# A change to a kernel

A Trainium2 kernel in Tile for eight cores. Each change is traced through the code before it is run; then its result is given, and at the end why.

## The reference

~~~python
import numpy as np
import jax
import jax.numpy as jnp
def _softmax(x, axis=-1):
    return jax.nn.softmax(x, axis=axis)
def _gelu(x):
    return jax.nn.gelu(x, approximate=True)
def _silu(x):
    return jax.nn.silu(x)
def _sigmoid(x):
    return jax.nn.sigmoid(x)
def _layernorm(x, axis=-1, eps=1e-5):
    m = jnp.mean(x, axis=axis, keepdims=True)
    v = jnp.var(x, axis=axis, keepdims=True)
    return (x - m) / jnp.sqrt(v + eps)
def _scatter_add(tgt, idx, src, axis=0):
    return tgt.at[idx].add(src)
def _segment_sum(src, seg, n):
    return jax.ops.segment_sum(src, seg, n)
kernel_name = 'mk_adj_preln_d1_adj_512_981dc4'
def setup_float32(seed: int = 0):
    np.random.seed(seed)
    _w = jnp.asarray
    def _rec_inputs():
        import jax
        import jax.numpy as jnp
        _gk = jax.random.key(0)
        x = 7.22e-05 + 1 * jax.random.normal(jax.random.fold_in(_gk, 1), (16, 1024, 512), jnp.float32)
        _a = jax.random.bernoulli(jax.random.fold_in(_gk, 2), 0.00390625, (16, 1024, 1024))
        _a = jnp.logical_or(_a, jnp.swapaxes(_a, -1, -2))
        _a = jnp.logical_or(_a, jnp.eye(1024, dtype=bool))
        _af = _a.astype(jnp.float32)
        _af = _af * jax.random.uniform(jax.random.fold_in(_gk, 3), (16, 1024, 1024), jnp.float32, 0.05, 1)
        adj = _af
        return x, adj
    x, adj = _rec_inputs()
    def _L0_gnn_setup():
        import jax, jax.numpy as jnp
        import numpy as np
        B, N, D = (8, 2048, 512)
        key = jax.random.key(0)
        ks = jax.random.split(key, 8)
        scale = 0.5 / np.sqrt(D)
        x = jax.random.normal(ks[0], (B, N, D), dtype=jnp.float32)
        adj = jax.random.uniform(ks[1], (B, N, N), dtype=jnp.float32)
        Wq_w = jax.random.normal(ks[2], (D, D), dtype=jnp.float32) * scale
        Wk_w = jax.random.normal(ks[3], (D, D), dtype=jnp.float32) * scale
        Wv_w = jax.random.normal(ks[4], (D, D), dtype=jnp.float32) * scale
        Wq_b = jnp.zeros((D,), dtype=jnp.float32)
        Wk_b = jnp.zeros((D,), dtype=jnp.float32)
        Wv_b = jnp.zeros((D,), dtype=jnp.float32)
        return {'x': x, 'adj': adj, 'Wq_w': Wq_w, 'Wq_b': Wq_b, 'Wk_w': Wk_w, 'Wk_b': Wk_b, 'Wv_w': Wv_w, 'Wv_b': Wv_b}
    _L0_gnn_all = _L0_gnn_setup()
    _L0_gnn_in = {k: v for k, v in _L0_gnn_all.items() if k in ('Wq_w', 'Wq_b', 'Wk_w', 'Wk_b', 'Wv_w', 'Wv_b', )}
    del _L0_gnn_all
    return {
        "x": x,
        "adj": adj,
        "L0_gnn_Wq_w": _L0_gnn_in["Wq_w"],
        "L0_gnn_Wq_b": _L0_gnn_in["Wq_b"],
        "L0_gnn_Wk_w": _L0_gnn_in["Wk_w"],
        "L0_gnn_Wk_b": _L0_gnn_in["Wk_b"],
        "L0_gnn_Wv_w": _L0_gnn_in["Wv_w"],
        "L0_gnn_Wv_b": _L0_gnn_in["Wv_b"],
    }
def reference_float32(x, adj, L0_gnn_Wq_w, L0_gnn_Wq_b, L0_gnn_Wk_w, L0_gnn_Wk_b, L0_gnn_Wv_w, L0_gnn_Wv_b):
    import jax
    import jax.numpy as jnp
    def _L0_gnn_ref(x, adj, Wq_w, Wq_b, Wk_w, Wk_b, Wv_w, Wv_b):
        import jax, jax.numpy as jnp
        import numpy as np
        B, N, D = (8, 2048, 512)
        query = jnp.einsum('bnd,od->bno', x, Wq_w) + Wq_b
        keyt = jnp.einsum('bnd,od->bno', x, Wk_w) + Wk_b
        value = jnp.einsum('bnd,od->bno', x, Wv_w) + Wv_b
        weight = jnp.einsum('bqd,bkd->bqk', query, keyt)
        weight = adj * jnp.exp(weight)
        weight = weight / jnp.sum(weight, axis=2, keepdims=True)
        return jnp.einsum('bqk,bkd->bqd', weight, value)
    h = jnp.maximum(_layernorm(x, axis=-1), 0.0)
    x = x + _L0_gnn_ref(h, adj, L0_gnn_Wq_w, L0_gnn_Wq_b, L0_gnn_Wk_w, L0_gnn_Wk_b, L0_gnn_Wv_w, L0_gnn_Wv_b)
    return x
_drawn_inputs = setup_float32
def setup_float32(seed=0):
    import zlib
    import numpy as np
    out = dict(_drawn_inputs(seed))
    spreads = {'L0_gnn_Wq_b': (0.0, 0.1), 'L0_gnn_Wk_b': (0.0, 0.1), 'L0_gnn_Wv_b': (0.0, 0.1)}
    factors = {}
    for name, (base, spread) in spreads.items():
        noise = np.random.default_rng([zlib.crc32(name.encode()), seed]).standard_normal(out[name].shape)
        drawn = base * np.exp(spread * noise) if base else spread * noise
        out[name] = jnp.asarray(drawn.astype(out[name].dtype))
    for name, factor in factors.items():
        out[name] = (out[name] * factor).astype(out[name].dtype)
    return out
def setup_inputs():
    return {k: jnp.asarray(v).astype(jnp.bfloat16) for k, v in setup_float32(0).items()}
def reference(**inputs):
    out = reference_float32(**{k: v.astype(jnp.float32) for k, v in inputs.items()})
    return jax.tree.map(lambda v: v.astype(jnp.bfloat16), out)
~~~

## The kernel

This version passes the check below.

~~~python
from concourse import mybir, bass
from concourse.libnrt import ArmIdentity
from concourse.kernels.custom_comms.operand import get_peer_info
from concourse.masks import make_identity
BF = mybir.dt.bfloat16
F32 = mybir.dt.float32
ALU = mybir.AluOpType
AF = mybir.ActivationFunctionType
ET = mybir.EngineType
N, D, EPS = 1024, 512, 1e-5
P = "L0_gnn_"
ALL = [list(range(8))]
def input_shard_spec():
    s = ("core_a", "core_b", "hbm")
    return {"x": (s, None, None), "adj": (s, None, None), P + "Wv_w": (s, None)}
def kernel(tc, ins, outs):
    nc = tc.nc
    x, adj, out = ins["x"], ins["adj"], outs[0]
    ov = out.rearrange("(r b) (t p) d -> r b t p d", r=8, p=128)
    pa = {}
    for k in range(128):
        a = ArmIdentity(k, n=128)
        pa[a.logical] = a.pa
    with (
        tc.tile_pool(name="const", bufs=1) as const,
        tc.tile_pool(name="recvp", bufs=1) as recvp,
        tc.tile_pool(name="work", bufs=2) as work,
        tc.tile_pool(name="small", bufs=4) as small,
        tc.tile_pool(name="psmm", bufs=4, space=bass.MemoryType.PSUM) as psmm,
        tc.tile_pool(name="psu", bufs=2, space=bass.MemoryType.PSUM) as psu,
        tc.tile_pool(name="psr", bufs=2, space=bass.MemoryType.PSUM) as psr,
    ):
        hrT = const.tile([128, 4, 4, 2, 4, 32], BF, name="hrT")
        warm = hrT[:].rearrange("p e c u a s -> p (e c u a s)")[:, 0:512]
        nc.vector.memset(warm, 0.0)
        ident = const.tile([128, 128], BF, name="ident")
        make_identity(nc, ident[:])
        epst = const.tile([128, 1], F32, name="epst")
        nc.vector.memset(epst[:], EPS)
        mhalf = const.tile([128, 8], F32, name="mhalf")
        nc.vector.memset(mhalf[:], -0.5)
        wq = const.tile([128, 4, D], BF, name="wq")
        wk = const.tile([128, 4, D], BF, name="wk")
        wv = const.tile([64, D], BF, name="wv")
        wvm = const.tile([128, 4, 64], BF, name="wvm")
        bq = const.tile([128, 4], BF, name="bq")
        bv = const.tile([128, D], BF, name="bv")
        x0p = [const.tile([128, 2, D], BF, name=f"x0p{g}") for g in range(4)]
        x1 = const.tile([128, 8, D], BF, name="x1")
        a4 = [[const.tile([128, 16, 256], BF, name=f"a4_{b}_{h}") for h in range(2)] for b in range(2)]
        recv = [recvp.tile([128, 7, D], BF, name=f"recv{k}") for k in range(8)]
        PAIRS = ((0, 1), (2, 3), (4, 5), (6, 7))
        def xt(b, t):
            if b == 1:
                return x1[:, t, :]
            g = next(g for g in range(4) if t in PAIRS[g])
            return x0p[g][:, PAIRS[g].index(t), :]
        xv = x.rearrange("b (t p) d -> b p t d", p=128)
        def load_x0(g):
            t = PAIRS[g][0]
            nc.sync.dma_start(x0p[g][:], xv[0, :, t:t + 2, :])
        def load_a(b, h):
            for q in range(4):
                src = adj[b, h * 512:(h + 1) * 512, q * 256:(q + 1) * 256].rearrange("(p r) c -> r p c", r=32)
                nc.sync.dma_start(a4[b][h][q * 32:(q + 1) * 32], src)
        wqv = ins[P + "Wq_w"].rearrange("(c p) d -> p c d", p=128)
        wkv = ins[P + "Wk_w"].rearrange("(c p) d -> p c d", p=128)
        load_x0(0)
        for c in range(4):
            if c == 1:
                load_x0(1)
            nc.sync.dma_start(wq[:, c, :], wqv[:, c, :])
            nc.sync.dma_start(wk[:, c, :], wkv[:, c, :])
            if c == 1:
                nc.sync.dma_start(bq[:], ins[P + "Wq_b"].rearrange("(c p) -> p c", p=128))
        nc.sync.dma_start(wv[:], ins[P + "Wv_w"][:, :])
        load_x0(2)
        load_x0(3)
        load_a(0, 0)
        nc.sync.dma_start(bv[:], ins[P + "Wv_b"][None, :].to_broadcast([128, D]))
        nc.sync.dma_start(x1[:], xv[1])
        load_a(0, 1)
        load_a(1, 0)
        load_a(1, 1)
        m = const.tile([128, 4, D], BF, name="m")
        wvt = const.tile([128, 8, 256], BF, name="wvt")
        cb = const.tile([128, 4], F32, name="cb")
        mv0 = [const.tile([128, 2, 2], F32, name=f"mv0_{g}") for g in range(4)]
        rs0 = [const.tile([128, 2], F32, name=f"rs0_{g}") for g in range(4)]
        mv1 = const.tile([128, 8, 2], F32, name="mv1")
        rs1 = const.tile([128, 8], F32, name="rs1")
        nb1 = const.tile([128, 8], F32, name="nb1")
        hT = [const.tile([128, 4, N], BF, name=f"hT{b}") for b in range(2)]
        bgd = []
        def fill(n):
            for _ in range(n):
                if bgd:
                    bgd.pop(0)()
        def dummies(n):
            ps = psu.tile([128, 512], F32, name="u")
            for _ in range(n):
                nc.tensor.matmul(ps[:], warm[:, 0:128], warm, start=True, stop=True)
        def bn0(st, g, k):
            nc.vector.bn_stats(st[:, k, :], x0p[g][:, k, :])
        def agg0(st, g):
            for k in range(2):
                nc.vector.bn_aggr(mv0[g][:, k, :], st[:, k, :])
        def sqrt0(g):
            nc.scalar.activation(rs0[g][:], mv0[g][:, :, 1], AF.Sqrt, bias=epst[:])
        def stats0(g):
            st = small.tile([128, 2, 6], F32, name="st")
            for k in range(2):
                bn0(st, g, k)
            agg0(st, g)
            sqrt0(g)
        def norm0(g):
            nc.vector.reciprocal(rs0[g][:], rs0[g][:])
            res = []
            for k in range(2):
                hn = small.tile([128, D], BF, name="hn")
                nc.vector.tensor_scalar(hn[:], x0p[g][:, k, :], mv0[g][:, k, 0:1], rs0[g][:, k:k + 1], ALU.subtract, ALU.mult)
                res.append(hn)
            return res
        def transpose_h(T, hn, dve=False, pool=None):
            hv = hT[0][:].rearrange("p c (t q s) -> p c t q s", t=8, q=4)
            ps = pool.tile([128, 4, 128], BF, name="mm" if pool is psmm else "rsum") if pool else psu.tile([128, 4, 128], BF, name="u")
            for c in range(4):
                nc.tensor.transpose(ps[:, c, :], hn[:, c * 128:(c + 1) * 128], ident[:])
            t0 = (T % 2) * 4
            dst = hv[:, :, t0:t0 + 4, T // 2, :]
            src = ps[:].rearrange("p c (t s) -> p c t s", t=4)
            if dve:
                nc.vector.tensor_scalar(dst, src, 0.0, None, ALU.max)
            else:
                nc.scalar.activation(dst, src, AF.Relu)
        def make_m(pss, ocs):
            for oc in ocs:
                for dc in range(4):
                    nc.tensor.matmul(pss[dc][:], wq[:, oc, dc * 128:(dc + 1) * 128], wk[:, oc, :], start=oc == 0, stop=oc == 3)
        def make_cb():
            ps = psr.tile([128, 4], F32, name="rsum")
            for ec in range(4):
                for oc in range(4):
                    nc.tensor.matmul(ps[:, ec:ec + 1], wk[:, oc, ec * 128:(ec + 1) * 128], bq[:, oc:oc + 1], start=oc == 0, stop=oc == 3)
            nc.scalar.copy(cb[:], ps[:])
        def make_wvt():
            ps = psu.tile([128, 4, 64], BF, name="u")
            for dc in range(4):
                nc.tensor.transpose(ps[:, dc, :], wv[:, dc * 128:(dc + 1) * 128], ident[0:64, 0:64])
            return ps
        def gather_wvt(ps):
            nc.vector.tensor_copy(wvm[:], ps[:])
            with tc.collective(replica_groups=ALL, shared_outs=[wvt[:]], sems=1, alternate_barrier_sems=True) as cc:
                cc.remote_dma_broadcast_einops(wvt[:], wvm[:].rearrange("p c o -> p (c o)"), remote_sem=cc.sems[0], repeat="R p f -> S p R f")
                cc.wait_inc(cc.sems[0], 16, acquire=[wvt[:]])
        def g_mm(b, ps, ec, i0, n):
            hv = hT[b][:].rearrange("p c (t q s) -> p c q t s", t=8, q=4)
            o = i0 % 512
            for dc in range(4):
                nc.tensor.matmul(ps[:, o:o + n], m[:, dc, ec * 128:(ec + 1) * 128], hv[:, dc, i0 // 256:(i0 + n) // 256],
                                 start=dc == 0, stop=dc == 3)
        def g_out(gT, ps, ec, ib):
            nc.scalar.activation(gT[:, ec, ib * 512:(ib + 1) * 512], ps[:], AF.Identity, bias=cb[:, ec:ec + 1])
        def make_g(b, gT, ib, nf=0, ecs=range(4)):
            for ec in ecs:
                ps = psmm.tile([128, 512], F32, name="mm")
                g_mm(b, ps, ec, ib * 512, 512)
                g_out(gT, ps, ec, ib)
                fill(nf)
        def make_v(b, v, ts, nf=0):
            for t in ts:
                ps = psmm.tile([128, D], F32, name="mm")
                for dc in range(4):
                    nc.tensor.matmul(ps[:], hT[b][:, dc, t * 128:(t + 1) * 128], wvt[:].rearrange("p r (c o) -> p c r o", c=4)[:, dc], start=dc == 0, stop=dc == 3)
                nc.scalar.copy(v[:, t, :].rearrange("p (h c) -> p h c", h=2)[:, :, 0:256], ps[:].rearrange("p (h c) -> p h c", h=2))
                fill(nf)
        def transpose_a(b, q):
            at = work.tile([128, 8, 256], BF, name="at", bufs=3)
            def one(t):
                src = a4[b][q // 2][:, (q % 2) * 8:(q % 2) * 8 + 8, t * 32:(t + 2) * 32].rearrange("p a (t s) -> p t a s", t=2)
                nc.vector.transpose(at[:, t:t + 2, :].rearrange("p t (a r) -> p t a r", r=32), src)
            for t in range(0, 8, 2):
                bgd.append(lambda t=t: one(t))
            return at
        def scores(b, gT, at, i0, n, nf=1, k=None):
            w = work.tile([128, 8, n], BF, name="w", bufs=3)
            k = k or 512 // n
            o = i0 % 256
            for t0 in range(0, 8, k):
                ps = psmm.tile([128, k, n], F32, name="mm")
                for t in range(k):
                    for dc in range(4):
                        nc.tensor.matmul(ps[:, t, :], hT[b][:, dc, (t0 + t) * 128:(t0 + t + 1) * 128], gT[:, dc, i0:i0 + n],
                                         start=dc == 0, stop=dc == 3)
                e = small.tile([128, k, n], BF, name="e", bufs=3)
                nc.scalar.activation(e[:], ps[:], AF.Exp)
                nc.vector.tensor_tensor(w[:, t0:t0 + k, :], e[:], at[:, t0:t0 + k, o:o + n], ALU.mult)
                fill(nf)
            return w
        ris = {}
        def attend_a(b, w, v, T, k=0, early=False):
            u = psu.tile([128, 257], F32, name="u")
            ri = small.tile([128, 1], F32, name="ri")
            ris[T] = ri
            if early:
                r = psmm.tile([128, 1], F32, name="mm")
            for t in range(8):
                if early and t == 6:
                    for z in range(8):
                        nc.tensor.matmul(r[:], w[:, z, :], v[:, z, 256:257], start=z == 0, stop=z == 7)
                    nc.vector.reciprocal(ri[:], r[:])
                n = 256 if early else 257
                nc.tensor.matmul(u[:, 0:n], w[:, t, k * 128:(k + 1) * 128], v[:, t, 0:n], start=t == 0, stop=t == 7)
            if not early:
                nc.vector.reciprocal(ri[:], u[:, 256:257])
            xo = xt(b, T)[:, 0:256]
            nc.vector.scalar_tensor_tensor(xo, u[:, 0:256], ri[:], xo, ALU.mult, ALU.add)
        def attend_b(b, w, v, T, k=0):
            u = psr.tile([128, 256], F32, name="rsum")
            for t in range(8):
                nc.tensor.matmul(u[:], w[:, t, k * 128:(k + 1) * 128], v[:, t, 258:514], start=t == 0, stop=t == 7)
            xo = xt(b, T)[:, 256:512]
            nc.vector.scalar_tensor_tensor(xo, u[:], ris[T][:], xo, ALU.mult, ALU.add)
        def attend(b, w, v, i0, nf=2):
            for k in range(2):
                attend_a(b, w, v, i0 // 128 + k, k)
                attend_b(b, w, v, i0 // 128 + k, k)
                fill(nf)
        def ln1():
            def st1(t):
                st = small.tile([128, 2, 6], F32, name="st")
                for k in range(2):
                    nc.vector.bn_stats(st[:, k, :], x1[:, t + k, :])
                for k in range(2):
                    nc.vector.bn_aggr(mv1[:, t + k, :], st[:, k, :])
            def rs():
                nc.gpsimd.tensor_scalar_add(rs1[:], mv1[:, :, 1], EPS)
                nc.gpsimd.tensor_tensor(rs1[:], rs1[:], mhalf[:], ALU.pow)
                nc.gpsimd.tensor_tensor(nb1[:], mv1[:, :, 0], rs1[:], ALU.mult)
                nc.gpsimd.tensor_scalar_mul(nb1[:], nb1[:], -1.0)
            for t in range(0, 8, 2):
                bgd.append(lambda t=t: st1(t))
            bgd.append(rs)
        def ln1b():
            held = {}
            def nr(t):
                hr = small.tile([128, D], BF, name="hn")
                nc.scalar.activation(hr[:], x1[:, t, :], AF.Relu, bias=nb1[:, t:t + 1], scale=rs1[:, t:t + 1])
                held[t] = hr
            def tr(t):
                nc.vector.transpose(hrT[:, :, :, t % 2, t // 2, :].rearrange("p e c s -> p c e s"),
                                    held.pop(t)[:].rearrange("p (c e s) -> p c e s", c=4, s=32))
            def step(t):
                if t < 8:
                    nr(t)
                    nc.gpsimd.tensor_tensor(x1[:, t, :], x1[:, t, :], bv[:], ALU.add)
                if t > 0:
                    tr(t - 1)
            for t in range(9):
                bgd.append(lambda t=t: step(t))
            bgd.append(shuffle)
        def shuffle():
            dst = hT[1][:].rearrange("p c (u q z) -> p (c u) q z", u=2, q=4)
            src = hrT[:].rearrange("p e c u a s -> p e (c u) (a s)")
            for q in range(4):
                for e in range(4):
                    nc.sync.dma_start(dst[e * 32:(e + 1) * 32, :, q, :], src[q * 32:(q + 1) * 32, e])
        def exchange(b, pieces):
            with tc.collective(replica_groups=ALL, sems=len(pieces), alternate_barrier_sems=True, shared_outs=[r[:] for r in recv]) as cc:
                for arm in tc.SwitchCoreId([ET.Pool, ET.SP], n=128):
                    rank = arm.logical % 8
                    base = arm.logical - rank
                    if rank == 0:
                        cc.wait_entry_barrier(synchronizes=[recv[0][:]])
                        tot = sum(bin(get_peer_info(pa[base + r], pa[base]).peer_dma_mask).count("1") for r in range(1, 8))
                        lag = {len(pieces) - 2: 2, len(pieces) - 1: 0} if len(pieces) > 8 else {}
                        own = list(pieces)
                        for s, (k, lo, hi) in enumerate(pieces):
                            for _ in range(lag.get(s, 1)):
                                ko, l, h = own.pop(0)
                                nc.sync.dma_start(ov[0, b, ko][:, l:h], xt(b, ko)[:, l:h])
                            cc.wait_inc(cc.sems[s], tot, acquire=[recv[k][:, :, lo:hi]])
                            nc.sync.dma_start(ov[1:8, b, k].rearrange("r p d -> p r d")[:, :, lo:hi], recv[k][:, :, lo:hi])
                    else:
                        to = get_peer_info(arm.pa, pa[base])
                        for s, (k, lo, hi) in enumerate(pieces):
                            cc.remote_dma(recv[k][:, rank - 1, lo:hi], xt(b, k)[:, lo:hi], remote_sem=cc.sems[s], pid=to.peer_pid,
                                          routing_id=to.peer_routing_id, dma_engine_mask=to.peer_dma_mask)
        def new_gv():
            v = work.tile([128, 8, 516], BF, name="v")
            nc.vector.memset(v[:, :, 256:258], 1.0)
            return work.tile([128, 4, N], BF, name="gT", bufs=1), v
        def add_bv0(g):
            for k in range(2):
                nc.gpsimd.tensor_tensor(x0p[g][:, k, :], x0p[g][:, k, :], bv[:], ALU.add)
        with tc.manual_schedule(engines={ET.PE, ET.DVE, ET.Activation, ET.Pool}):
            dums = small.tile([128, 1], F32, name="dums", bufs=1)
            nc.scalar.activation(dums[:], epst[:], AF.Sqrt)
            dummies(7)
            pss = []
            for dc in range(4):
                psm = psmm.tile([128, D], F32, name="mm")
                pss.append(psm)
            make_m(pss, (0, 1, 2))
            stats0(0)
            stats0(1)
            h = norm0(0) + norm0(1)
            transpose_h(0, h[0])
            transpose_h(1, h[1])
            transpose_h(2, h[2], True, psr)
            transpose_h(3, h[3], True, psr)
            make_m(pss, (3,))
            psw = make_wvt()
            st2 = small.tile([128, 2, 6], F32, name="st")
            bn0(st2, 2, 0)
            gather_wvt(psw)
            bn0(st2, 2, 1)
            agg0(st2, 2)
            for dc in range(4):
                nc.scalar.copy(m[:, dc, :], pss[dc][:])
            sqrt0(2)
            st3 = small.tile([128, 2, 6], F32, name="st")
            bn0(st3, 3, 0)
            h = norm0(2)
            bn0(st3, 3, 1)
            agg0(st3, 3)
            g0, v0 = new_gv()
            pg = []
            for ec in range(2):
                psg = psu.tile([128, 512], F32, name="u")
                pg.append(psg)
            hv = hT[0][:].rearrange("p c (t q s) -> p c q t s", t=8, q=4)
            for dc in range(4):
                for ec in range(2):
                    nc.tensor.matmul(pg[ec][:], m[:, dc, ec * 128:(ec + 1) * 128], hv[:, dc, 0:2], start=dc == 0, stop=dc == 3)
            make_cb()
            g_out(g0, pg[0], 0, 0)
            sqrt0(3)
            h += norm0(3)
            transpose_h(4, h[0], False, psmm)
            transpose_h(5, h[1], False, psmm)
            g_out(g0, pg[1], 1, 0)
            make_g(0, g0, 0, 0, (2, 3))
            transpose_h(6, h[2], True, psr)
            transpose_h(7, h[3], True, psr)
            dume = small.tile([128, 1], F32, name="dume", bufs=1)
            nc.scalar.activation(dume[:], epst[:], AF.Exp)
            ln1()
            at0 = transpose_a(0, 0)
            at1 = transpose_a(0, 1)
            pg = []
            for ec in range(2):
                psg = psu.tile([128, 512], F32, name="u")
                pg.append(psg)
                g_mm(0, psg, ec, 512, 256)
            for ec in range(2):
                g_mm(0, pg[ec], ec, 768, 256)
                g_out(g0, pg[ec], ec, 1)
                fill(3)
            make_g(0, g0, 1, 2, (2, 3))
            for g in range(4):
                add_bv0(g)
            make_v(0, v0, range(3), 1)
            ln1b()
            make_v(0, v0, range(3, 8), 1)
            w0 = scores(0, g0, at0, 0, 256, 1)
            w1 = scores(0, g0, at1, 256, 256, 1)
            at2 = transpose_a(0, 2)
            attend(0, w0, v0, 0, 2)
            fill(99)
            at3 = transpose_a(0, 3)
            w2 = scores(0, g0, at2, 512, 256, 0)
            attend(0, w1, v0, 256, 2)
            fill(99)
            w3 = scores(0, g0, at3, 768, 256)
            at0 = transpose_a(1, 0)
            attend(0, w2, v0, 512)
            fill(99)
            g1, v1 = new_gv()
            make_g(1, g1, 0)
            attend(0, w3, v0, 768)
            at1 = transpose_a(1, 1)
            make_g(1, g1, 1, 1)
            exchange(0, [(k, 0, D) for k in range(8)])
            fill(99)
            w = scores(1, g1, at0, 0, 128, 0)
            at2 = transpose_a(1, 2)
            make_v(1, v1, range(8), 1)
            attend_a(1, w, v1, 0)
            for T in range(1, 7):
                wn = scores(1, g1, (at0, at1, at2, at3 if T > 5 else None)[T // 2], T * 128, 128, 0)
                attend_b(1, w, v1, T - 1)
                w = wn
                attend_a(1, w, v1, T)
                if T == 2:
                    at3 = transpose_a(1, 3)
                fill(1)
            attend_b(1, w, v1, 6)
            w = scores(1, g1, at3, 896, 128, 0, k=2)
            attend_a(1, w, v1, 7, early=True)
            attend_b(1, w, v1, 7)
            exchange(1, [(k, 0, D) for k in range(4)] + [(k, lo, lo + 256) for k in (4, 5, 6, 7) for lo in (0, 256)])
~~~

## The check

Each version is built for the chip and then run in the instruction-level simulator with its race detector on. The run must end, and the outputs must be finite and agree with the reference within bounds. A version can fail by a data race, a semaphore race, a deadlock, NaN or inf, wrong values, a read of memory that it has not written, or a refusal by the build. The simulator fills memory that was never written with NaN and refuses most reads of bytes that still belong to an earlier tile. Tile gives a tile its slot at its first write; tiles of one tag take their slots in the order in which the code first writes them, while other ready work may be reordered; a deadlock over slots is found when the kernel is built.

## Change 1, to the kernel above

~~~diff
--- before.py
+++ after.py
@@ -12,7 +12,7 @@
 ALL = [list(range(8))]
 def input_shard_spec():
     s = ("core_a", "core_b", "hbm")
-    return {"x": (s, None, None), "adj": (s, None, None), P + "Wv_w": (s, None)}
+    return {"x": (s, None, None), "adj": (s, None, None), P + "Wk_w": (None, s[:2]), P + "Wq_w": (None, s[2])}
 def kernel(tc, ins, outs):
     nc = tc.nc
     x, adj, out = ins["x"], ins["adj"], outs[0]
@@ -39,52 +39,56 @@
         nc.vector.memset(epst[:], EPS)
         mhalf = const.tile([128, 8], F32, name="mhalf")
         nc.vector.memset(mhalf[:], -0.5)
-        wq = const.tile([128, 4, D], BF, name="wq")
-        wk = const.tile([128, 4, D], BF, name="wk")
-        wv = const.tile([64, D], BF, name="wv")
-        wvm = const.tile([128, 4, 64], BF, name="wvm")
+        wq = const.tile([128, 4, 256], BF, name="wq")
+        wk = const.tile([128, 4, 128], BF, name="wk")
+        wv = const.tile([128, 4, D], BF, name="wv")
+        msl = const.tile([128, 258], BF, name="msl")
         bq = const.tile([128, 4], BF, name="bq")
         bv = const.tile([128, D], BF, name="bv")
         x0p = [const.tile([128, 2, D], BF, name=f"x0p{g}") for g in range(4)]
         x1 = const.tile([128, 8, D], BF, name="x1")
         a4 = [[const.tile([128, 16, 256], BF, name=f"a4_{b}_{h}") for h in range(2)] for b in range(2)]
         recv = [recvp.tile([128, 7, D], BF, name=f"recv{k}") for k in range(8)]
-        PAIRS = ((0, 1), (2, 3), (4, 5), (6, 7))
+        PAIRS = ((0, 2), (4, 6), (1, 3), (5, 7))
         def xt(b, t):
             if b == 1:
                 return x1[:, t, :]
             g = next(g for g in range(4) if t in PAIRS[g])
             return x0p[g][:, PAIRS[g].index(t), :]
         xv = x.rearrange("b (t p) d -> b p t d", p=128)
+        x0v = x.rearrange("b (u w p) d -> b w p u d", w=2, p=128)
         def load_x0(g):
-            t = PAIRS[g][0]
-            nc.sync.dma_start(x0p[g][:], xv[0, :, t:t + 2, :])
-        def load_a(b, h):
+            u = 2 * (g % 2)
+            nc.sync.dma_start(x0p[g][:], x0v[0, g // 2, :, u:u + 2, :])
+        def load_a(b, h, n=1):
             for q in range(4):
                 src = adj[b, h * 512:(h + 1) * 512, q * 256:(q + 1) * 256].rearrange("(p r) c -> r p c", r=32)
-                nc.sync.dma_start(a4[b][h][q * 32:(q + 1) * 32], src)
-        wqv = ins[P + "Wq_w"].rearrange("(c p) d -> p c d", p=128)
-        wkv = ins[P + "Wk_w"].rearrange("(c p) d -> p c d", p=128)
+                for z in range(0, 16, 16 // n):
+                    nc.sync.dma_start(a4[b][h][q * 32:(q + 1) * 32, z:z + 16 // n], src[:, z:z + 16 // n])
+        wqv = ins[P + "Wq_w"].rearrange("(p c) d -> p c d", p=128)
+        wkv = ins[P + "Wk_w"].rearrange("(p c) d -> p c d", p=128)
+        wvv = ins[P + "Wv_w"].rearrange("(c p) d -> p c d", p=128)
         load_x0(0)
+        load_x0(1)
         for c in range(4):
-            if c == 1:
-                load_x0(1)
-            nc.sync.dma_start(wq[:, c, :], wqv[:, c, :])
-            nc.sync.dma_start(wk[:, c, :], wkv[:, c, :])
-            if c == 1:
-                nc.sync.dma_start(bq[:], ins[P + "Wq_b"].rearrange("(c p) -> p c", p=128))
-        nc.sync.dma_start(wv[:], ins[P + "Wv_w"][:, :])
+            nc.sync.dma_start(wv[:, c, :], wvv[:, c, :])
         load_x0(2)
+        nc.sync.dma_start(wk[:], wkv)
+        nc.sync.dma_start(bq[:], ins[P + "Wq_b"].rearrange("(p c) -> p c", p=128))
+        nc.sync.dma_start(wq[:], wqv)
         load_x0(3)
-        load_a(0, 0)
+        for t in range(0, 8):
+            nc.sync.dma_start(x1[:, t, :], xv[1, :, t, :])
+        load_a(0, 0, 2)
         nc.sync.dma_start(bv[:], ins[P + "Wv_b"][None, :].to_broadcast([128, D]))
-        nc.sync.dma_start(x1[:], xv[1])
         load_a(0, 1)
         load_a(1, 0)
         load_a(1, 1)
-        m = const.tile([128, 4, D], BF, name="m")
-        wvt = const.tile([128, 8, 256], BF, name="wvt")
+        mg = const.tile([128, 8, 258], BF, name="mg")
+        wvt = const.tile([128, 4, D], BF, name="wvt")
         cb = const.tile([128, 4], F32, name="cb")
+        nm = const.tile([128, 1], F32, name="nm")
+        ssq = const.tile([128, 1], F32, name="ssq")
         mv0 = [const.tile([128, 2, 2], F32, name=f"mv0_{g}") for g in range(4)]
         rs0 = [const.tile([128, 2], F32, name=f"rs0_{g}") for g in range(4)]
         mv1 = const.tile([128, 8, 2], F32, name="mv1")
@@ -107,12 +111,12 @@
                 nc.vector.bn_aggr(mv0[g][:, k, :], st[:, k, :])
         def sqrt0(g):
             nc.scalar.activation(rs0[g][:], mv0[g][:, :, 1], AF.Sqrt, bias=epst[:])
-        def stats0(g):
-            st = small.tile([128, 2, 6], F32, name="st")
-            for k in range(2):
-                bn0(st, g, k)
-            agg0(st, g)
-            sqrt0(g)
+        def stats_act(g, k):
+            junk = small.tile([128, D], BF, name="junk", bufs=1)
+            nc.scalar.activation(junk[:], x0p[g][:, k, :], AF.Copy, scale=-1.0 / D, accum_out=nm[:])
+            yield
+            nc.scalar.activation(junk[:], x0p[g][:, k, :], AF.Square, bias=nm[:], accum_out=ssq[:])
+            yield
         def norm0(g):
             nc.vector.reciprocal(rs0[g][:], rs0[g][:])
             res = []
@@ -133,31 +137,34 @@
                 nc.vector.tensor_scalar(dst, src, 0.0, None, ALU.max)
             else:
                 nc.scalar.activation(dst, src, AF.Relu)
-        def make_m(pss, ocs):
-            for oc in ocs:
-                for dc in range(4):
-                    nc.tensor.matmul(pss[dc][:], wq[:, oc, dc * 128:(dc + 1) * 128], wk[:, oc, :], start=oc == 0, stop=oc == 3)
-        def make_cb():
-            ps = psr.tile([128, 4], F32, name="rsum")
-            for ec in range(4):
+        def make_wvt(c):
+            ps = psmm.tile([128, 4, 128], BF, name="mm")
+            for dc in range(4):
+                nc.tensor.transpose(ps[:, dc, :], wv[:, c, dc * 128:(dc + 1) * 128], ident[:])
+            return ps
+        def make_m():
+            ps = psu.tile([128, 2, 128], F32, name="u")
+            for dc in range(2):
                 for oc in range(4):
-                    nc.tensor.matmul(ps[:, ec:ec + 1], wk[:, oc, ec * 128:(ec + 1) * 128], bq[:, oc:oc + 1], start=oc == 0, stop=oc == 3)
-            nc.scalar.copy(cb[:], ps[:])
-        def make_wvt():
-            ps = psu.tile([128, 4, 64], BF, name="u")
-            for dc in range(4):
-                nc.tensor.transpose(ps[:, dc, :], wv[:, dc * 128:(dc + 1) * 128], ident[0:64, 0:64])
-            return ps
-        def gather_wvt(ps):
-            nc.vector.tensor_copy(wvm[:], ps[:])
-            with tc.collective(replica_groups=ALL, shared_outs=[wvt[:]], sems=1, alternate_barrier_sems=True) as cc:
-                cc.remote_dma_broadcast_einops(wvt[:], wvm[:].rearrange("p c o -> p (c o)"), remote_sem=cc.sems[0], repeat="R p f -> S p R f")
-                cc.wait_inc(cc.sems[0], 16, acquire=[wvt[:]])
+                    nc.tensor.matmul(ps[:, dc, :], wq[:, oc, dc * 128:(dc + 1) * 128], wk[:, oc, :], start=oc == 0, stop=oc == 3)
+            pc = psr.tile([128, 1], F32, name="rsum")
+            for oc in range(4):
+                nc.tensor.matmul(pc[:], wk[:, oc, :], bq[:, oc:oc + 1], start=oc == 0, stop=oc == 3)
+            nc.vector.tensor_copy(msl[:, 256:257], pc[:])
+            nc.vector.tensor_tensor(msl[:, 257:258], pc[:], msl[:, 256:257], ALU.subtract)
+            nc.vector.tensor_copy(msl[:, 0:256], ps[:].rearrange("p c e -> p (c e)"))
+        def gather_m():
+            with tc.collective(replica_groups=ALL, shared_outs=[mg[:]], sems=1, alternate_barrier_sems=True) as cc:
+                cc.remote_dma_broadcast_einops(mg[:], msl[:], remote_sem=cc.sems[0], repeat="R p f -> S p R f")
+                cc.wait_inc(cc.sems[0], 16, acquire=[mg[:]])
+        def get_cb():
+            cv = mg[:].rearrange("p (c a) f -> p a c f", a=2)[:, 0]
+            nc.vector.tensor_tensor(cb[:, :, None], cv[:, :, 256:257], cv[:, :, 257:258], ALU.add)
         def g_mm(b, ps, ec, i0, n):
             hv = hT[b][:].rearrange("p c (t q s) -> p c q t s", t=8, q=4)
             o = i0 % 512
             for dc in range(4):
-                nc.tensor.matmul(ps[:, o:o + n], m[:, dc, ec * 128:(ec + 1) * 128], hv[:, dc, i0 // 256:(i0 + n) // 256],
+                nc.tensor.matmul(ps[:, o:o + n], mg[:, 2 * ec + dc // 2, (dc % 2) * 128:(dc % 2) * 128 + 128], hv[:, dc, i0 // 256:(i0 + n) // 256],
                                  start=dc == 0, stop=dc == 3)
         def g_out(gT, ps, ec, ib):
             nc.scalar.activation(gT[:, ec, ib * 512:(ib + 1) * 512], ps[:], AF.Identity, bias=cb[:, ec:ec + 1])
@@ -171,7 +178,7 @@
             for t in ts:
                 ps = psmm.tile([128, D], F32, name="mm")
                 for dc in range(4):
-                    nc.tensor.matmul(ps[:], hT[b][:, dc, t * 128:(t + 1) * 128], wvt[:].rearrange("p r (c o) -> p c r o", c=4)[:, dc], start=dc == 0, stop=dc == 3)
+                    nc.tensor.matmul(ps[:], hT[b][:, dc, t * 128:(t + 1) * 128], wvt[:, dc, :], start=dc == 0, stop=dc == 3)
                 nc.scalar.copy(v[:, t, :].rearrange("p (h c) -> p h c", h=2)[:, :, 0:256], ps[:].rearrange("p (h c) -> p h c", h=2))
                 fill(nf)
         def transpose_a(b, q):
@@ -297,72 +304,71 @@
             dums = small.tile([128, 1], F32, name="dums", bufs=1)
             nc.scalar.activation(dums[:], epst[:], AF.Sqrt)
             dummies(7)
-            pss = []
-            for dc in range(4):
-                psm = psmm.tile([128, D], F32, name="mm")
-                pss.append(psm)
-            make_m(pss, (0, 1, 2))
-            stats0(0)
-            stats0(1)
-            h = norm0(0) + norm0(1)
+            st0 = small.tile([128, 2, 6], F32, name="st")
+            bn0(st0, 0, 0)
+            bn0(st0, 0, 1)
+            agg0(st0, 0)
+            sa = stats_act(1, 1)
+            next(sa)
+            st1 = small.tile([128, 2, 6], F32, name="st")
+            bn0(st1, 1, 0)
+            nc.vector.bn_aggr(mv0[1][:, 0, :], st1[:, 0, :])
+            sqrt0(0)
+            next(sa)
+            nc.scalar.activation(rs0[1][:, 0:1], mv0[1][:, 0, 1:2], AF.Sqrt, bias=epst[:])
+            nc.scalar.activation(rs0[1][:, 1:2], ssq[:], AF.Sqrt, bias=epst[:], scale=1.0 / D)
+            h = norm0(0)
+            nc.vector.reciprocal(rs0[1][:], rs0[1][:])
+            for k in range(2):
+                hn = small.tile([128, D], BF, name="hn")
+                h.append(hn)
+            nc.vector.tensor_scalar(h[2][:], x0p[1][:, 0, :], mv0[1][:, 0, 0:1], rs0[1][:, 0:1], ALU.subtract, ALU.mult)
+            nc.vector.tensor_scalar(h[3][:], x0p[1][:, 1, :], nm[:], rs0[1][:, 1:2], ALU.add, ALU.mult)
+            for c in range(4):
+                psw = make_wvt(c)
+                if c == 3:
+                    nc.vector.tensor_copy(wvt[:, :, c * 128:(c + 1) * 128], psw[:])
+                else:
+                    nc.scalar.copy(wvt[:, :, c * 128:(c + 1) * 128], psw[:])
             transpose_h(0, h[0])
-            transpose_h(1, h[1])
-            transpose_h(2, h[2], True, psr)
-            transpose_h(3, h[3], True, psr)
-            make_m(pss, (3,))
-            psw = make_wvt()
+            transpose_h(2, h[1])
+            transpose_h(4, h[2], True, psr)
+            transpose_h(6, h[3], True, psr)
             st2 = small.tile([128, 2, 6], F32, name="st")
             bn0(st2, 2, 0)
-            gather_wvt(psw)
             bn0(st2, 2, 1)
             agg0(st2, 2)
-            for dc in range(4):
-                nc.scalar.copy(m[:, dc, :], pss[dc][:])
+            g0, v0 = new_gv()
+            make_v(0, v0, range(1))
             sqrt0(2)
+            make_m()
+            gather_m()
+            h = norm0(2)
             st3 = small.tile([128, 2, 6], F32, name="st")
             bn0(st3, 3, 0)
-            h = norm0(2)
             bn0(st3, 3, 1)
             agg0(st3, 3)
-            g0, v0 = new_gv()
-            pg = []
-            for ec in range(2):
-                psg = psu.tile([128, 512], F32, name="u")
-                pg.append(psg)
-            hv = hT[0][:].rearrange("p c (t q s) -> p c q t s", t=8, q=4)
-            for dc in range(4):
-                for ec in range(2):
-                    nc.tensor.matmul(pg[ec][:], m[:, dc, ec * 128:(ec + 1) * 128], hv[:, dc, 0:2], start=dc == 0, stop=dc == 3)
-            make_cb()
-            g_out(g0, pg[0], 0, 0)
+            make_v(0, v0, range(1, 2))
             sqrt0(3)
             h += norm0(3)
-            transpose_h(4, h[0], False, psmm)
-            transpose_h(5, h[1], False, psmm)
-            g_out(g0, pg[1], 1, 0)
-            make_g(0, g0, 0, 0, (2, 3))
-            transpose_h(6, h[2], True, psr)
+            make_v(0, v0, range(2, 3))
+            transpose_h(1, h[0], True)
+            transpose_h(3, h[1], True)
+            make_v(0, v0, range(3, 4))
+            transpose_h(5, h[2], True, psr)
             transpose_h(7, h[3], True, psr)
             dume = small.tile([128, 1], F32, name="dume", bufs=1)
             nc.scalar.activation(dume[:], epst[:], AF.Exp)
             ln1()
             at0 = transpose_a(0, 0)
+            make_v(0, v0, range(4, 8), 1)
             at1 = transpose_a(0, 1)
-            pg = []
-            for ec in range(2):
-                psg = psu.tile([128, 512], F32, name="u")
-                pg.append(psg)
-                g_mm(0, psg, ec, 512, 256)
-            for ec in range(2):
-                g_mm(0, pg[ec], ec, 768, 256)
-                g_out(g0, pg[ec], ec, 1)
-                fill(3)
-            make_g(0, g0, 1, 2, (2, 3))
+            get_cb()
+            make_g(0, g0, 0, 2)
             for g in range(4):
                 add_bv0(g)
-            make_v(0, v0, range(3), 1)
             ln1b()
-            make_v(0, v0, range(3, 8), 1)
+            make_g(0, g0, 1, 2)
             w0 = scores(0, g0, at0, 0, 256, 1)
             w1 = scores(0, g0, at1, 256, 256, 1)
             at2 = transpose_a(0, 2)
~~~

### Trace

1. The hunks, in order.
 - `input_shard_spec`: `Wv_w` becomes whole; `Wk_w` columns are split over `s[:2]` and `Wq_w` columns over `s[2]`.
 - Tiles: `wq` [128,4,256], `wk` [128,4,128], `wv` [128,4,512]; `wvm` goes, `msl` [128,258] comes. `PAIRS`, `load_x0`, `load_a` and the weight loads change; `x1` loads in eight parts.
 - `m` becomes `mg` [128,8,258]; `wvt` becomes [128,4,512]; `nm` and `ssq` are new.
 - `stats_act` replaces `stats0`, with a new tag `junk`.
 - `make_wvt`, `make_m`, `gather_m` and `get_cb` replace the old builders (tags `mm`, `u`, `rsum`). `g_mm` and `make_v` read the new layouts.
 - The opening schedule is rewritten: V is made before G.

2. Shards. The four-way split gives `Wk_w` [512,128], and the two-way split gives `Wq_w` [512,256]. `"(p c) d -> p c d"` with p=128 gives c=4 for both, so `wk[:]` and `wq[:]` fit. Is the contraction row the same on both sides? Wq, Wk and bq all use (p c), so slot (p, oc) is row 4p+oc in each. The sum over o is complete.

3. Gather layout. `make_m` writes `ps[:, dc, :]` = d rows of local chunk dc by 128 e columns. `msl[:, 0:256]` holds (dc, e). With rank = (core_a, core_b, hbm), e chunk = r//2 and d half = r%2. `g_mm` reads `mg[:, 2 * ec + dc // 2, (dc % 2) * 128 ...]`: ec=0, dc=0 gives rank 0, columns 0:128; ec=1, dc=3 gives rank 3, columns 128:256; ec=3, dc=3 gives rank 7. This agrees with the axis order the old spec used for `Wv_w` with `p r`. The indices hold.

4. Bias. `pc[:]` is 128 e values from wk and bq. `msl[:, 256:257]` is its bf16 rounding and 257 the remainder; the subtract has one PSUM input and one SBUF input, which the Trainium skill's PSUM page allows. `get_cb` takes even ranks (`a=2`, `[:, 0]`), so four e chunks, [128,4,1] on all three operands. Dropped bk terms depend only on the query and cancel in the softmax, and bv is added to the residual later.

5. PSUM groups. `make_m` puts two groups in one bank, each with `start` at oc=0. Does the second clear the first? dc=0 has completed its four matmuls before dc=1 starts, and its data stays. `pc` is a single group in a different bank.

6. V weights. `wv[:, c, :]` holds rows o=c*128+p; transposing gives `ps[:, dc, :]` [d, o], copied to `wvt[:, :, c*128:(c+1)*128]`. c runs 0 to 3, so all 512 columns are written before `make_v` reads `wvt[:, dc, :]`. Transpose output is bf16 like its input and `ident` is [128,128].

7. x0 tiles. `load_x0(0)`: w=0, u=0:2, tiles 0 and 2. g=1: tiles 4, 6. g=2: w=1, tiles 1, 3. g=3: tiles 5, 7. These equal `PAIRS`, and `xt` follows by index. Do the halves in `load_a(0, 0, 2)` cover 16? z=0 and z=8, eight rows each.

8. Can `make_v` run on half of hT? `transpose_h(T)` fills t0=(T%2)*4 through t0+3 at q=T//2. Even T=0,2,4,6 fill t=0..3 for all four q, which are columns 0:512. `make_v(0, v0, range(1))` through `range(3, 4)` read t=0..3 only, after those four transposes in the code. `range(4, 8)` follows T=1,3,5,7. `make_g` needs all t and comes later.

9. Statistics on ScalarE. Copy with scale -1/512 accumulates -mean into fp32 `nm`; Square with `bias=nm` accumulates the squared deviations into `ssq`; Sqrt with scale 1/512 and `epst` gives the deviation. Is `nm` read before it lands? The Trainium skill warns that an accumulator output used as the next op's scale can be stale without a semaphore; the tiles are tracked and the wait is generated. `h[3]` adds `nm`, correct in sign. Is `mv0[1][:, 1]` read unwritten? `norm0(1)` and `agg0(st1, 1)` are never called, and every read of `mv0[1]` and `st1` has index 0. Both halves of `rs0[1]` are written before its reciprocal.

10. Slots. `hn` has four slots: h[0..3], then `norm0(2)` and `norm0(3)` reuse them after transposes 0,2,4,6, which precede them on PE. `st`: st0 to st3 fill four. `junk` has one slot and is one tile written twice on one engine. `mm`: four wvt tiles, each drained by ACT or DVE without depending on later PE work; then `make_v`. `u`: dummies, which no engine reads, then T0, T2, make_m, T1, T3, two at a time, each of these drained earlier in its engine's order. `rsum`: T4, T6, pc, T5, T7; T4's drain on DVE precedes the `pc` copies. No cycle appears.

11. Background queue. `ln1` queues five items, `at0` four; `make_v(4..8, 1)` pops four stats. `at1` adds four. `make_g(…0, 2)` pops eight: rs, at0's four, three of at1. `ln1b` adds ten; the next `make_g` pops eight: at1's last and steps 0 to 6. `scores` w0 then pops step 7, step 8 and shuffle after its first three pieces. So at0 and at1 are written before their `scores`, rs before step 0, and shuffle is issued before `make_g(1, g1, 0)`.

12. Collective. `msl` has all 258 columns written before the broadcast reads it. `mg` has no earlier user, and `wait_inc(..., 16, acquire=[mg[:]])` orders its readers. The count 16 is kept from the same broadcast over the same eight ranks; only the row length moves from 512 to 516 bytes. DVE stalls in `get_cb` until Pool finishes, and nothing remote waits on that DVE.

13. Space: wq -2048, wk -3072, wv +3072, mg and msl about +64 with padding, nm/ssq +64, `junk` +1024: a net decrease.

14. Nothing found fails. The riskiest new access is `mg` by rank order, closed by `2 * ec + dc // 2` against the spec; next is the half-filled hT, closed by the even tile order. What remains uncertain is the builder's acceptance of the 516-byte broadcast and the accumulator activations. The forecast is a pass.

Verdict before the run: it passes the check (chance of passing: 82 in 100).

### Result

The version passed the check.

## Why change 1 passed

A near version produced NaN or inf:

~~~text
concourse.bass_interp.WorkerFailure: Worker process crashed during simulation: 6 (exit code 1)
Worker 6 raised bass_rust.NonfiniteError: msl_129 has 1 nan elements, 0.0030281007751937986%
~~~

From that version to this one:

~~~diff
--- before.py
+++ after.py
@@ -151,5 +151,6 @@
             for oc in range(4):
                 nc.tensor.matmul(pc[:], wk[:, oc, :], bq[:, oc:oc + 1], start=oc == 0, stop=oc == 3)
-            nc.vector.tensor_copy(msl[:, 256:258].bitcast(F32), pc[:])
+            nc.vector.tensor_copy(msl[:, 256:257], pc[:])
+            nc.vector.tensor_tensor(msl[:, 257:258], pc[:], msl[:, 256:257], ALU.subtract)
             nc.vector.tensor_copy(msl[:, 0:256], ps[:].rearrange("p c e -> p (c e)"))
         def gather_m():
@@ -158,5 +159,6 @@
                 cc.wait_inc(cc.sems[0], 16, acquire=[mg[:]])
         def get_cb():
-            nc.scalar.copy(cb[:, :, None], mg[:].rearrange("p (c a) f -> p a c f", a=2)[:, 0, :, 256:258].bitcast(F32))
+            cv = mg[:].rearrange("p (c a) f -> p a c f", a=2)[:, 0]
+            nc.vector.tensor_tensor(cb[:, :, None], cv[:, :, 256:257], cv[:, :, 257:258], ALU.add)
         def g_mm(b, ps, ec, i0, n):
             hv = hT[b][:].rearrange("p c (t q s) -> p c q t s", t=8, q=4)
~~~

The easiest place to break was columns 256 and 257 of `msl`, which carry the fp32 bias through a BF tile. The near version wrote `msl[:, 256:258].bitcast(F32)`: the low half of an fp32 word is arbitrary mantissa bits, and read as bf16 it is NaN when its exponent field is all ones and its fraction is not zero. The message says `msl_129 has 1 nan elements` on worker 6, 0.0030281 percent. `msl` holds 128 × 258 = 33024 elements, and one of them is that percentage. The message gives no column, but the two versions differ only in how columns 256 and 257 are written and read back, and the passing one takes the same `pc` and stays finite. The high half of a finite fp32 cannot be a bf16 NaN, so the element is such a low half.

Here `tensor_copy(msl[:, 256:257], pc[:])` rounds to bf16 and the `ALU.subtract` line stores the remainder, so each column is an ordinary finite bf16. `get_cb` adds them into fp32 `cb`.

The rule, that the elements of `msl` must be finite when read as bf16, comes from the message. In the near version `get_cb` read the same bits back with `.bitcast(F32)`, so a chip moving raw bytes would likely recover the bias; not run. Indexing also holds: `mg[:, 2 * ec + dc // 2, ...]` matches rank = 2 × column chunk + row half under the new spec.

The trace in hindsight. The forecast was right. Steps 3 and 4 decided it: the rank order of `mg`, and the rounding plus remainder in `msl`. Step 4 described that pair correctly but never asked what a raw fp32 in those two columns would do, so the near version's danger went unnamed.

Step 12 is false in "DVE stalls in get_cb until Pool finishes": `cc.wait_inc` executes nothing by default and holds no engine. `get_cb` reads `mg`, which is in `acquire=`, so it waits for the count of 16, eight senders adding 2 each.

The pass settles the doubts of step 14: the 516-byte broadcast row and the `accum_out` activations were accepted.

To carry over. When a change packs fp32 values into a bf16 tile to ship them with other data, check whether each half stays finite when read as bf16; a rounded value plus its remainder does, a bitcast need not.
